# A change to a kernel

A Trainium2 kernel in Tile for eight cores. Each change is traced through the code before it is run; then its result is given, and at the end why.

## The inputs

From the reference program:

~~~python
kernel_name = 'mk_xattn_ffn_d1_seqx_r4_37f202'
~~~

The reference program's inputs, by name, type and shape, before any split over the cores:

~~~text
x: bfloat16 [8, 112, 256]
ctx_1024: bfloat16 [8, 375, 256]
L0_ffn_gate_w: bfloat16 [256, 8]
L0_ffn_w1: bfloat16 [8, 256, 1024]
L0_ffn_b1: bfloat16 [8, 1024]
L0_ffn_w2: bfloat16 [8, 1024, 256]
L0_ffn_b2: bfloat16 [8, 256]
~~~

## The kernel

This version passes the check below.

~~~python
from concourse import mybir
from concourse.replica_groups import CoreAddress, get_dma_mask_from_physical, logical_to_physical_core_id
F32 = mybir.dt.float32
F16 = mybir.dt.float16
BF = mybir.dt.bfloat16
U32 = mybir.dt.uint32
I32 = mybir.dt.int32
ACTF = mybir.ActivationFunctionType
OP = mybir.AluOpType
AX = mybir.AxisListType
T, D, V, E, FF = 112, 256, 375, 8, 1024
NB, JB = 3, 16
CAP = NB * JB
NB2 = 4
MW = 2 * NB * JB + 2
VP, VJ = 125, 3
G = E + 1
EPS = 1e-5
NARM = 512
ALL8 = ("core_a", "core_b", "hbm")
def input_shard_spec():
    return {
        "x": (ALL8, None, None),
        "ctx_1024": (ALL8, None, None),
        "L0_ffn_w1": (ALL8, None, None),
        "L0_ffn_b1": (ALL8, None),
        "L0_ffn_w2": (ALL8, None, None),
        "L0_ffn_b2": (ALL8, None),
    }
def peer_masks(chip, node):
    phys = [logical_to_physical_core_id(8 * chip + r, node) for r in range(8)]
    return [get_dma_mask_from_physical(phys[r], phys[0]) for r in range(1, 8)]
def kernel(tc, ins, outs):
    nc = tc.nc
    x_in, ctx_in = ins["x"], ins["ctx_1024"]
    gw_in = ins["L0_ffn_gate_w"]
    w1_in, b1_in, w2_in, b2_in = (ins["L0_ffn_" + n] for n in ("w1", "b1", "w2", "b2"))
    out = outs[0]
    pe, dve, act, pool = nc.tensor, nc.vector, nc.scalar, nc.gpsimd
    with (
        tc.sbuf_pool(name="sb", bufs=1) as sb,
        tc.psum_pool(name="psH", bufs=3) as psH,
        tc.psum_pool(name="psY", bufs=3) as psY,
        tc.psum_pool(name="psC", bufs=1) as psC,
    ):
        recv = sb.tile([128, E, MW], BF, name="recv")
        recv_t = recv[:, :, :2 * CAP].rearrange("p r (k i j) -> p r k i j", k=2, i=NB)
        recv2 = sb.tile([128, E, 2, NB2, JB], BF, name="recv2")
        yr2 = sb.tile([128, NB2, D], BF, name="yrb")
        every2 = sb.tile([T, E, D], BF, name="every2")
        yr = [sb.tile([128, D], BF, name=f"yr{i}") for i in range(NB)]
        near = sb.tile([T, 3, D], BF, name="near")
        far = sb.tile([T, 4, D], BF, name="far")
        shared = [recv[:], *[t[:] for t in yr], near[:], far[:], recv2[:], yr2[:], every2[:]]
        def dummies(n, ps=psY, cols=512):
            d_ps = ps.tile([128, 512], F32, name="d_ps", tag="y" if ps is psY else "h")
            for _ in range(n):
                pe.matmul(d_ps[:, :cols], lhsT=zeros[:, :128], rhs=zeros[:, :cols], start=True, stop=True)
        with (
            tc.collective(replica_groups=[list(range(8))], shared_outs=shared, sems=NB + 6) as cc,
            tc.manual_schedule(),
        ):
            x_sb = sb.tile([T, D], BF, name="x_sb")
            nc.sync.dma_start(out=x_sb[:], in_=x_in[0])
            ctx = sb.tile([VP, VJ, D], BF, name="ctx")
            nc.scalar.dma_start(out=ctx[:], in_=ctx_in[0].rearrange("(p j) d -> p j d", j=VJ))
            gw = sb.tile([128, 2, E], BF, name="gw")
            nc.sync.dma_start(out=gw[:], in_=gw_in[:, :].rearrange("(k p) e -> p k e", p=128))
            b1r = sb.tile([8, 128], BF, name="b1r")
            nc.sync.dma_start(out=b1r[:], in_=b1_in[0].rearrange("(c p) -> c p", p=128))
            b2r = sb.tile([1, D], BF, name="b2r")
            nc.sync.dma_start(out=b2r[:], in_=b2_in[:, :])
            w1 = sb.tile([128, 2, FF], BF, name="w1")
            nc.sync.dma_start(out=w1[:], in_=w1_in[0].rearrange("(k p) f -> p k f", p=128))
            w2 = sb.tile([128, 8, D], BF, name="w2")
            nc.sync.dma_start(out=w2[:], in_=w2_in[0].rearrange("(c p) d -> p c d", p=128))
            act.preload_act_table_set("natural_log_exp_and_others")
            zeros = sb.tile([128, 512], BF, name="zeros")
            dve.memset(zeros[:], 0.0)
            avg = sb.tile([128, 128], BF, name="avg")
            dve.memset(avg[:], 1.0 / D)
            ident = sb.tile([128, 128], BF, name="ident")
            pool.memset(ident[:], 1.0)
            pool.affine_select(out=ident[:], in_=ident[:], compare_op=OP.is_equal, fill=0.0,
                               base=0, pattern=[[-1, 128]], channel_multiplier=1)
            identh = sb.tile([128, 128], F16, name="identh")
            dve.tensor_copy(out=identh[:], in_=ident[:])
            mhalf = sb.tile([T, 1], F32, name="mhalf")
            dve.memset(mhalf[:], -0.5)
            ones_h = sb.tile([1, 128], F16, name="ones_h")
            dve.memset(ones_h[:], 1.0)
            ones_t = sb.tile([T, 128], F16, name="ones_t")
            dve.memset(ones_t[:], 1.0)
            ones_b = sb.tile([1, 128], BF, name="ones_b")
            dve.memset(ones_b[:], 1.0)
            gg = sb.tile([128, 2, 2, G], F16, name="gg")
            dve.memset(gg[:, :, 0, E:G], 1.0 / D)
            dve.memset(gg[:, :, 1, E:G], 0.0)
            utri = sb.tile([T, T], F16, name="utri")
            pool.memset(utri[:], 1.0)
            pool.affine_select(out=utri[:], in_=utri[:], compare_op=OP.is_ge, fill=0.0,
                               base=0, pattern=[[1, T]], channel_multiplier=-1)
            iota_e = sb.tile([T, E], U32, name="iota_e")
            pool.iota(iota_e[:], pattern=[[1, E]], base=0, channel_multiplier=0)
            base_e = sb.tile([1, E], F16, name="base_e")
            pool.iota(base_e[:], pattern=[[128, E]], base=0, channel_multiplier=0,
                      allow_small_or_imprecise_dtypes=True)
            dummies(6)
            st1 = sb.tile([T, 6], F32, name="st1")
            dve.bn_stats(out=st1[:], in_=x_sb[:])
            mv1 = sb.tile([T, 2], F32, name="mv1")
            dve.bn_aggr(out=mv1[:], in_=st1[:])
            xch = sb.tile([T, D], F16, name="xch")
            dve.tensor_scalar(out=xch[:], in0=x_sb[:], scalar1=mv1[:, 0:1], scalar2=None, op0=OP.subtract)
            xcl = sb.tile([T, D], F16, name="xcl")
            dve.scalar_tensor_tensor(out=xcl[:], in0=x_sb[:], scalar=mv1[:, 0:1], in1=xch[:],
                                     op0=OP.subtract, op1=OP.subtract)
            nmx1 = sb.tile([T, 1], F32, name="nmx1")
            rs1 = sb.tile([T, 1], F32, name="rs1")
            pool.tensor_scalar(out=rs1[:], in0=mv1[:, 1:2], scalar1=EPS, scalar2=None, op0=OP.add)
            pool.tensor_tensor(out=rs1[:], in0=rs1[:], in1=mhalf[:], op=OP.pow)
            nrs1 = sb.tile([T, 1], F32, name="nrs1")
            pool.tensor_scalar(out=nrs1[:], in0=rs1[:], scalar1=-1.0, scalar2=None, op0=OP.mult)
            pool.tensor_scalar(out=nmx1[:], in0=mv1[:, 0:1], scalar1=-1.0, scalar2=None, op0=OP.mult)
            iota_s = sb.tile([T, NB, E, JB], F16, name="iota_s")
            pool.iota(iota_s[:], pattern=[[JB, NB], [128, E], [1, JB]], base=1, channel_multiplier=0,
                      allow_small_or_imprecise_dtypes=True)
            ctxT = sb.tile([128, 2, VJ, VP], BF, name="ctxT")
            cps = [psH.tile([128, VJ, 128], BF, name="c_ps", tag="h") for _ in range(2)]
            xh_ps = psC.tile([128, 2, T], F16, name="xh_ps", tag="c0")
            for k in range(2):
                for j in range(VJ):
                    pe.transpose(cps[k][:, j, :VP], ctx[:, j, k * 128:(k + 1) * 128], ident[:VP, :VP])
                if k == 0:
                    for kk in range(2):
                        pe.transpose(xh_ps[:, kk, :], xch[:, kk * 128:(kk + 1) * 128], identh[:T, :T])
            gm_ps = psY.tile([128, E], F32, name="gm_ps", tag="y")
            for k in range(2):
                pe.matmul(gm_ps[:], lhsT=avg[:], rhs=gw[:, k, :], start=(k == 0), stop=(k == 1))
            xl_ps = psC.tile([128, 2, T], F16, name="xl_ps", tag="c1")
            for k in range(2):
                pe.transpose(xl_ps[:, k, :], xcl[:, k * 128:(k + 1) * 128], identh[:T, :T])
            dve.tensor_copy(out=ctxT[:, 0, :, :], in_=cps[0][:, :, :VP])
            act.copy(out=ctxT[:, 1, :, :], in_=cps[1][:, :, :VP])
            xhT = sb.tile([128, 2, T], F16, name="xhT")
            dve.tensor_copy(out=xhT[:], in_=xh_ps[:])
            xlT = sb.tile([128, 2, T], F16, name="xlT")
            act.copy(out=xlT[:], in_=xl_ps[:])
            s_ps = psH.tile([T, VJ, VP], F32, name="s_ps", tag="h")
            for n, (lhs, k) in enumerate(((xhT, 0), (xhT, 1), (xlT, 0), (xlT, 1))):
                pe.matmul(s_ps[:], lhsT=lhs[:, k, :], rhs=ctxT[:, k, :, :], start=(n == 0), stop=(n == 3))
            gc = sb.tile([128, 2, E], F32, name="gc")
            dve.tensor_tensor(out=gc[:], in0=gw[:], in1=gm_ps[:, None, :].broadcast_to([128, 2, E]), op=OP.subtract)
            dve.tensor_copy(out=gg[:, :, 0, :E], in_=gc[:])
            dve.tensor_tensor(out=gg[:, :, 1, :E], in0=gc[:], in1=gg[:, :, 0, :E], op=OP.subtract)
            cg_ps = psY.tile([VP, VJ, 2, G], F32, name="cg_ps", tag="y")
            for j in range(VJ):
                for k in range(2):
                    pe.matmul(cg_ps[:, j, :, :], lhsT=ctxT[:, k, j, :], rhs=gg[:, k, :, :], start=(k == 0), stop=(k == 1))
            xg_ps = psY.tile([T, 2, G], F32, name="xg_ps", tag="y")
            for k in range(2):
                pe.matmul(xg_ps[:], lhsT=xhT[:, k, :], rhs=gg[:, k, :, :], start=(k == 0), stop=False)
            for k in range(2):
                pe.matmul(xg_ps[:, 0, :], lhsT=xlT[:, k, :], rhs=gg[:, k, 0, :], start=False, stop=(k == 1))
            dummies(3, psH)
            nmx = sb.tile([T, 1], F32, name="nmx")
            junk = sb.tile([T, VJ, VP], BF, name="junk")
            dve.tensor_scalar(out=junk[:], in0=s_ps[:], scalar1=nrs1[:], scalar2=3.0e38,
                              op0=OP.mult, op1=OP.min, accum_out=nmx[:])
            prob = sb.tile([T, VJ, VP], F16, name="prob")
            ssum = sb.tile([T, 1], F32, name="ssum")
            act.activation(out=prob[:], in_=s_ps[:], func=ACTF.Exp, bias=nmx[:], scale=rs1[:], accum_out=ssum[:])
            cg = sb.tile([VP, VJ, G], F32, name="cg")
            dve.tensor_reduce(out=cg[:], in_=cg_ps[:].rearrange("p j h g -> p j g h"), op=OP.add, axis=AX.X)
            cgh = sb.tile([VP, VJ, G], F16, name="cgh")
            dve.tensor_copy(out=cgh[:], in_=cg[:])
            cgl = sb.tile([VP, VJ, G], F16, name="cgl")
            dve.tensor_tensor(out=cgl[:], in0=cg[:], in1=cgh[:], op=OP.subtract)
            xl = sb.tile([T, G], F32, name="xl")
            dve.tensor_reduce(out=xl[:], in_=xg_ps[:].rearrange("p h g -> p g h"), op=OP.add, axis=AX.X)
            pT_ps = psC.tile([VP, VJ, T], F16, name="pT_ps", tag="c0")
            for j in range(VJ):
                pe.transpose(pT_ps[:, j, :], prob[:, j, :], identh[:T, :T])
            rsum = sb.tile([T, 1], F32, name="rsum")
            dve.reciprocal(out=rsum[:], in_=ssum[:])
            dgh = sb.tile([T, T], F16, name="dgh")
            dve.tensor_scalar(out=dgh[:], in0=identh[:T, :T], scalar1=ssum[:], scalar2=None, op0=OP.mult)
            pT = sb.tile([VP, VJ, T], F16, name="pT")
            dve.tensor_copy(out=pT[:], in_=pT_ps[:])
            lp_ps = psC.tile([T, G], F32, name="lp_ps", tag="c1")
            for n, (g, j) in enumerate([(g, j) for g in (cgh, cgl) for j in range(VJ)]):
                pe.matmul(lp_ps[:], lhsT=pT[:, j, :], rhs=g[:, j, :], start=(n == 0), stop=(n == 5))
            u_ps = psY.tile([T, D], F32, name="u_ps", tag="y")
            pe.matmul(u_ps[:], lhsT=dgh[:], rhs=x_sb[:], start=True, stop=False)
            for j in range(VJ):
                pe.matmul(u_ps[:], lhsT=pT[:, j, :], rhs=ctx[:, j, :], start=False, stop=(j == VJ - 1))
            lg = sb.tile([T, G], F32, name="lg")
            dve.scalar_tensor_tensor(out=lg[:], in0=lp_ps[:], scalar=rsum[:], in1=xl[:], op0=OP.mult, op1=OP.add)
            mx8 = sb.tile([T, 8], F32, name="mx8")
            dve.max(out=mx8[:], in_=lg[:, :E])
            d2 = sb.tile([T, 1], F32, name="d2")
            dve.tensor_scalar(out=d2[:], in0=lg[:, E:G], scalar1=lg[:, E:G], scalar2=-1.0, op0=OP.mult, op1=OP.mult)
            ix8 = sb.tile([T, 8], U32, name="ix8")
            dve.max_index(out=ix8[:], in_max=mx8[:], in_values=lg[:, :E])
            nd2 = sb.tile([T, 1], F32, name="nd2")
            dve.tensor_scalar(out=nd2[:], in0=d2[:], scalar1=EPS, scalar2=None, op0=OP.add)
            oneh = sb.tile([T, E], F16, name="oneh")
            dve.tensor_tensor(out=oneh[:], in0=iota_e[:], in1=ix8[:, 0:1].broadcast_to([T, E]), op=OP.is_equal)
            m2 = sb.tile([T, 1], F32, name="m2")
            dve.tensor_tensor(out=m2[:], in0=lg[:, E:G], in1=mv1[:, 0:1], op=OP.add)
            pos_ps = psC.tile([T, E], F32, name="pos_ps", tag="c0")
            pe.matmul(pos_ps[:], lhsT=ones_h[:, :T], rhs=base_e[:], start=True, stop=False)
            pe.matmul(pos_ps[:], lhsT=utri[:], rhs=oneh[:], start=False, stop=True)
            cnt_ps = psC.tile([128, E], F32, name="cnt_ps", tag="c1")
            pe.matmul(cnt_ps[:], lhsT=ones_t[:], rhs=oneh[:], start=True, stop=True)
            sq = sb.tile([T, D], F32, name="sq")
            vs2 = sb.tile([T, 1], F32, name="vs2")
            act.activation(out=sq[:], in_=u_ps[:], func=ACTF.Square, bias=nmx1[:], scale=rsum[:], accum_out=vs2[:])
            lnv = sb.tile([T, 1], F32, name="lnv")
            act.activation(out=lnv[:], in_=vs2[:], func=ACTF.Ln, bias=nd2[:], scale=1.0 / D)
            rs2 = sb.tile([T, 1], F32, name="rs2")
            act.activation(out=rs2[:], in_=lnv[:], func=ACTF.Exp, scale=-0.5)
            x2 = sb.tile([T, D], F32, name="x2")
            act.activation(out=x2[:], in_=u_ps[:], func=ACTF.Copy, scale=rsum[:])
            junk8 = sb.tile([T, E], F32, name="junk8")
            slot = sb.tile([T, 1], F32, name="slot")
            dve.tensor_tensor_reduce(out=junk8[:], in0=pos_ps[:], in1=oneh[:], scale=1.0, scalar=0.0,
                                     op0=OP.mult, op1=OP.add, accum_out=slot[:])
            xc2 = sb.tile([T, D], F16, name="xc2")
            dve.tensor_scalar(out=xc2[:], in0=u_ps[:], scalar1=rsum[:], scalar2=m2[:], op0=OP.mult, op1=OP.subtract)
            P = sb.tile([T, NB, E, JB], F16, name="P")
            dve.tensor_scalar(out=P[:], in0=iota_s[:], scalar1=slot[:], scalar2=rs2[:], op0=OP.is_equal, op1=OP.mult)
            msg = sb.tile([128, E, MW], BF, name="msg")
            msg_t = msg[:, :, :2 * CAP].rearrange("p r (k i j) -> p r k i j", k=2, i=NB)
            cnt8 = sb.tile([128, E], F32, name="cnt8")
            dve.max(out=cnt8[:], in_=cnt_ps[:])
            dve.tensor_copy(out=msg[:, :, 2 * CAP:], in_=cnt8[:, None, 0:1].broadcast_to([128, E, 2]))
            dummies(3, psH)
            for k in range(2):
                g_ps = psH.tile([128, NB, E, JB], F32, name="g_ps", tag="h")
                pe.matmul(g_ps[:], lhsT=xc2[:, k * 128:(k + 1) * 128], rhs=P[:], start=True, stop=True)
                dst = msg_t[:, :, k, :, :].rearrange("p e i j -> p i e j")
                if k == 0:
                    dve.tensor_copy(out=dst, in_=g_ps[:])
                else:
                    act.copy(out=dst, in_=g_ps[:])
            cc.remote_dma_broadcast_einops(recv[:], msg[:], remote_sem=cc.sems[0], rearrange="R p S f -> S p R f")
            cc.wait_inc(cc.sems[0], 16, acquire=[recv[:]])
            nb = sb.tile([T, 1], F32, name="nb")
            dve.tensor_scalar(out=nb[:], in0=mx8[:, 0:1], scalar1=rs2[:], scalar2=-1.0, op0=OP.mult, op1=OP.mult)
            wsum = sb.tile([T, 1], F32, name="wsum")
            act.activation(out=junk8[:], in_=lg[:, :E], func=ACTF.Exp, bias=nb[:], scale=rs2[:], accum_out=wsum[:])
            b1T_ps = psC.tile([128, 8], BF, name="b1T_ps", tag="c1")
            pe.transpose(b1T_ps[:], b1r[:], ident[:8, :8])
            b1T = sb.tile([128, 8], F32, name="b1T")
            dve.tensor_copy(out=b1T[:], in_=b1T_ps[:])
            wt = sb.tile([T, 1], F32, name="wt")
            dve.tensor_tensor(out=wsum[:], in0=wsum[:], in1=rs2[:], op=OP.mult)
            dve.reciprocal(out=wt[:], in_=wsum[:])
            act.preload_act_table(ACTF.Gelu)
            y_ps = [psY.tile([128, D], F32, name=f"y_ps{i}", tag="y") for i in range(NB)]
            for i in range(NB):
                pe.matmul(y_ps[i][:], lhsT=ones_b[:], rhs=b2r[:], start=True, stop=False)
            PT = sb.tile([128, NB, T], F16, name="PT")
            pt_ps = psC.tile([128, NB, T], F16, name="pt_ps", tag="c0")
            for i in range(NB):
                pe.transpose(pt_ps[:, i, :], P[:, i, :, :], identh[:T, :T])
            dve.tensor_copy(out=PT[:], in_=pt_ps[:])
            most = sb.tile([1, E], F32, name="most")
            dve.tensor_copy(out=most[:], in_=recv[0:1, :, 2 * CAP])
            dve.max(out=most[:], in_=most[:])
            most_i = sb.tile([1, 1], I32, name="most_i")
            dve.tensor_copy(out=most_i[:], in_=most[:, 0:1])
            hT = [sb.tile([128, NB, 128], BF, name=f"hT{c}") for c in range(8)]
            def up(c):
                h_ps = psH.tile([128, NB, E, JB], F32, name="h_ps", tag="h")
                for k in range(2):
                    pe.matmul(h_ps[:], lhsT=w1[:, k, c * 128:(c + 1) * 128],
                              rhs=recv_t[:, :, k, :, :].rearrange("p r i j -> p i r j"),
                              start=(k == 0), stop=(k == 1))
                act.activation(out=hT[c][:], in_=h_ps[:].rearrange("p i r j -> p i (r j)"),
                               func=ACTF.Gelu, bias=b1T[:, c:c + 1], scale=1.0)
            def down(c, blocks):
                for i in blocks:
                    pe.matmul(y_ps[i][:], lhsT=hT[c][:, i, :], rhs=w2[:, c, :], start=False, stop=(c == 7))
            for c in range(8):
                up(c)
                if c >= 2:
                    down(c - 2, range(NB - 1))
            for i in range(NB - 1):
                down(6, [i])
                down(7, [i])
            for c in range(8):
                down(c, [NB - 1])
            yb = [sb.tile([128, D], BF, name=f"yb{i}") for i in range(NB)]
            o_ps = psC.tile([T, D], F32, name="o_ps", tag="c1")
            for i in range(NB):
                dve.tensor_copy(out=yb[i][:], in_=y_ps[i][:])
                cc.remote_dma_broadcast_einops(yr[i][:], yb[i][:], remote_sem=cc.sems[1 + i],
                                               rearrange="R (S a) f -> S (R a) f")
                cc.wait_inc(cc.sems[1 + i], 16, acquire=[yr[i][:]])
            for i in range(NB):
                pe.matmul(o_ps[:], lhsT=PT[:, i, :], rhs=yr[i][:], start=(i == 0), stop=(i == NB - 1))
            res = sb.tile([T, D], BF, name="res")
            dve.scalar_tensor_tensor(out=res[:], in0=o_ps[:], scalar=wt[:], in1=x2[:], op0=OP.mult, op1=OP.add)
            masks = [bin(m).count("1") for m in peer_masks(0, 0)]
            for arm in tc.SwitchCoreId([mybir.EngineType.Pool, mybir.EngineType.SP], n=NARM):
                rank = arm.logical % 8
                if rank == 0:
                    nc.sync.dma_start(out=out[0], in_=res[:])
                    cc.wait_inc(cc.sems[NB + 1], sum(masks[:3]), acquire=[near[:]])
                    nc.sync.dma_start(out=out[1:4, :, :].rearrange("r p f -> p r f"), in_=near[:])
                    cc.wait_inc(cc.sems[NB + 2], sum(masks[3:]), acquire=[far[:]])
                    nc.sync.dma_start(out=out[4:, :, :].rearrange("r p f -> p r f"), in_=far[:])
                else:
                    phys = logical_to_physical_core_id(arm.logical - rank, arm.node_id_4)
                    to = CoreAddress.from_physical(phys)
                    dst = near[:, rank - 1, :] if rank < 4 else far[:, rank - 4, :]
                    cc.remote_dma(dst, res[:], remote_sem=cc.sems[NB + 1 + rank // 4], pid=to.pnc,
                                  routing_id=to.rid, dma_engine_mask=get_dma_mask_from_physical(arm.pa.phys, phys))
            over = nc.values_load(most_i[0:1, 0:1])
            with tc.If(over > CAP):
                base = sb.tile([T, D], F32, name="base")
                dve.scalar_tensor_tensor(out=base[:], in0=o_ps[:], scalar=wt[:], in1=x2[:], op0=OP.mult, op1=OP.add)
                iota2 = sb.tile([T, NB2, E, JB], F16, name="iota2")
                pool.iota(iota2[:], pattern=[[JB, NB2], [128, E], [1, JB]], base=CAP + 1, channel_multiplier=0,
                          allow_small_or_imprecise_dtypes=True)
                P2 = sb.tile([T, NB2, E, JB], F16, name="P2")
                dve.tensor_scalar(out=P2[:], in0=iota2[:], scalar1=slot[:], scalar2=rs2[:],
                                  op0=OP.is_equal, op1=OP.mult)
                msg2 = sb.tile([128, E, 2, NB2, JB], BF, name="msg2")
                for k in range(2):
                    g_ps = psH.tile([128, NB2, E, JB], F32, name="g2_ps", tag="h")
                    pe.matmul(g_ps[:], lhsT=xc2[:, k * 128:(k + 1) * 128], rhs=P2[:], start=True, stop=True)
                    dve.tensor_copy(out=msg2[:, :, k, :, :].rearrange("p e i j -> p i e j"), in_=g_ps[:])
                cc.remote_dma_broadcast_einops(recv2[:].rearrange("p r k i j -> p r (k i j)"),
                                               msg2[:].rearrange("p s k i j -> p s (k i j)"),
                                               remote_sem=cc.sems[NB + 3], rearrange="R p S f -> S p R f")
                cc.wait_inc(cc.sems[NB + 3], 16, acquire=[recv2[:]])
                PT2 = sb.tile([128, NB2, T], F16, name="PT2")
                pt_ps = psC.tile([128, NB2, T], F16, name="pt2_ps", tag="c0")
                for i in range(NB2):
                    pe.transpose(pt_ps[:, i, :], P2[:, i, :, :], identh[:T, :T])
                dve.tensor_copy(out=PT2[:], in_=pt_ps[:])
                y2_ps = [psY.tile([128, 2, D], F32, name=f"y2_ps{i}", tag="y") for i in range(2)]
                hT2 = [sb.tile([128, NB2, 128], BF, name=f"hTb{c}") for c in range(8)]
                for c in range(8):
                    h_ps = psH.tile([128, NB2, E, JB], F32, name="h2_ps", tag="h")
                    for k in range(2):
                        pe.matmul(h_ps[:], lhsT=w1[:, k, c * 128:(c + 1) * 128],
                                  rhs=recv2[:, :, k, :, :].rearrange("p r i j -> p i r j"),
                                  start=(k == 0), stop=(k == 1))
                    act.activation(out=hT2[c][:], in_=h_ps[:].rearrange("p i r j -> p i (r j)"),
                                   func=ACTF.Gelu, bias=b1T[:, c:c + 1], scale=1.0)
                for i in range(NB2):
                    pe.matmul(y2_ps[i // 2][:, i % 2, :], lhsT=ones_b[:], rhs=b2r[:], start=True, stop=False)
                    for c in range(8):
                        pe.matmul(y2_ps[i // 2][:, i % 2, :], lhsT=hT2[c][:, i, :], rhs=w2[:, c, :],
                                  start=False, stop=(c == 7))
                yb2 = sb.tile([128, NB2, D], BF, name="yb2")
                for i in range(2):
                    dve.tensor_copy(out=yb2[:, 2 * i:2 * i + 2, :], in_=y2_ps[i][:])
                cc.remote_dma_broadcast_einops(yr2[:].rearrange("p i d -> p (i d)"),
                                               yb2[:].rearrange("p i d -> p (i d)"), remote_sem=cc.sems[NB + 4],
                                               rearrange="R (S a) f -> S (R a) f")
                cc.wait_inc(cc.sems[NB + 4], 16, acquire=[yr2[:]])
                o2_ps = psY.tile([T, D], F32, name="o2_ps", tag="y")
                for i in range(NB2):
                    pe.matmul(o2_ps[:], lhsT=PT2[:, i, :], rhs=yr2[:, i, :], start=(i == 0), stop=(i == NB2 - 1))
                res2 = sb.tile([T, D], BF, name="res2")
                dve.scalar_tensor_tensor(out=res2[:], in0=o2_ps[:], scalar=wt[:], in1=base[:],
                                         op0=OP.mult, op1=OP.add)
                cc.remote_dma_broadcast_einops(every2[:], res2[:], remote_sem=cc.sems[NB + 5],
                                               repeat="R p f -> S p R f")
                cc.wait_inc(cc.sems[NB + 5], 16, acquire=[every2[:]])
                nc.sync.dma_start(out=out[:, :, :].rearrange("r p f -> p r f"), in_=every2[:])
~~~

## The check

Each version is built for the chip and then run in the instruction-level simulator with its race detector on. The run must end, and the outputs must be finite and agree with the reference within bounds. A version can fail by a data race, a semaphore race, a deadlock, NaN or inf, wrong values, a read of memory that it has not written, or a refusal by the build. The simulator fills memory that was never written with NaN and refuses most reads of bytes that still belong to an earlier tile. Tile gives a tile its slot at its first write; tiles of one tag take their slots in the order in which the code first writes them, while other ready work may be reordered; a deadlock over slots is found when the kernel is built. The race detector takes semaphore waits and drains, with what follows from them, as order. Queue order serves between TensorE's matmuls and transposes, except in the row-tile case below; on another engine it does not order a compute instruction's write after an earlier compute instruction's read, whatever the distance. It also counts as data races, when nothing orders them, two engines on one PSUM bank and 32-partition quadrant, reads included; two matmuls from different row tiles of one tiling mode into one bank and quadrant; and two Pool instructions in which different Q7 cores both read or both write the same 16 partitions, the cores being counted from each operand's start partition. A wait on an engine's compute instruction covers its earlier compute instructions. Most reads of SBUF or PSUM bytes last written under another tensor's name are refused, padding included.

## Change 1, to the kernel above

~~~diff
--- before.py
+++ after.py
@@ -220,8 +220,6 @@
             act.activation(out=lnv[:], in_=vs2[:], func=ACTF.Ln, bias=nd2[:], scale=1.0 / D)
             rs2 = sb.tile([T, 1], F32, name="rs2")
             act.activation(out=rs2[:], in_=lnv[:], func=ACTF.Exp, scale=-0.5)
-            x2 = sb.tile([T, D], F32, name="x2")
-            act.activation(out=x2[:], in_=u_ps[:], func=ACTF.Copy, scale=rsum[:])
             junk8 = sb.tile([T, E], F32, name="junk8")
             slot = sb.tile([T, 1], F32, name="slot")
             dve.tensor_tensor_reduce(out=junk8[:], in0=pos_ps[:], in1=oneh[:], scale=1.0, scalar=0.0,
@@ -235,7 +233,7 @@
             cnt8 = sb.tile([128, E], F32, name="cnt8")
             dve.max(out=cnt8[:], in_=cnt_ps[:])
             dve.tensor_copy(out=msg[:, :, 2 * CAP:], in_=cnt8[:, None, 0:1].broadcast_to([128, E, 2]))
-            dummies(3, psH)
+            dummies(4, psH)
             for k in range(2):
                 g_ps = psH.tile([128, NB, E, JB], F32, name="g_ps", tag="h")
                 pe.matmul(g_ps[:], lhsT=xc2[:, k * 128:(k + 1) * 128], rhs=P[:], start=True, stop=True)
@@ -246,6 +244,8 @@
                     act.copy(out=dst, in_=g_ps[:])
             cc.remote_dma_broadcast_einops(recv[:], msg[:], remote_sem=cc.sems[0], rearrange="R p S f -> S p R f")
             cc.wait_inc(cc.sems[0], 16, acquire=[recv[:]])
+            x2 = sb.tile([T, D], F32, name="x2")
+            dve.tensor_scalar(out=x2[:], in0=u_ps[:], scalar1=rsum[:], scalar2=None, op0=OP.mult)
             nb = sb.tile([T, 1], F32, name="nb")
             dve.tensor_scalar(out=nb[:], in0=mx8[:, 0:1], scalar1=rs2[:], scalar2=-1.0, op0=OP.mult, op1=OP.mult)
             wsum = sb.tile([T, 1], F32, name="wsum")
@@ -259,13 +259,14 @@
             dve.reciprocal(out=wt[:], in_=wsum[:])
             act.preload_act_table(ACTF.Gelu)
             y_ps = [psY.tile([128, D], F32, name=f"y_ps{i}", tag="y") for i in range(NB)]
-            for i in range(NB):
-                pe.matmul(y_ps[i][:], lhsT=ones_b[:], rhs=b2r[:], start=True, stop=False)
             PT = sb.tile([128, NB, T], F16, name="PT")
             pt_ps = psC.tile([128, NB, T], F16, name="pt_ps", tag="c0")
             for i in range(NB):
                 pe.transpose(pt_ps[:, i, :], P[:, i, :, :], identh[:T, :T])
             dve.tensor_copy(out=PT[:], in_=pt_ps[:])
+            dummies(3, psH)
+            for i in range(NB):
+                pe.matmul(y_ps[i][:], lhsT=ones_b[:], rhs=b2r[:], start=True, stop=False)
             most = sb.tile([1, E], F32, name="most")
             dve.tensor_copy(out=most[:], in_=recv[0:1, :, 2 * CAP])
             dve.max(out=most[:], in_=most[:])
@@ -287,10 +288,11 @@
                 up(c)
                 if c >= 2:
                     down(c - 2, range(NB - 1))
-            for i in range(NB - 1):
-                down(6, [i])
-                down(7, [i])
-            for c in range(8):
+            down(6, range(NB - 1))
+            down(0, [NB - 1])
+            down(1, [NB - 1])
+            down(7, range(NB - 1))
+            for c in range(2, 8):
                 down(c, [NB - 1])
             yb = [sb.tile([128, D], BF, name=f"yb{i}") for i in range(NB)]
             o_ps = psC.tile([T, D], F32, name="o_ps", tag="c1")
~~~

### Trace

1. Hunks in order.
   - Hunk 1 removes the ScalarE write of `x2` from `u_ps` (psY, tag "y").
   - Hunk 2 changes `dummies(3, psH)` to `dummies(4, psH)`: one tile of tag "h", four matmuls.
   - Hunk 3 writes `x2` on VectorE from `u_ps`, after the broadcast and `cc.wait_inc(cc.sems[0], 16, ...)`.
   - Hunk 4 moves the three `b2r` matmuls on `y_ps[i]` (tag "y") below the `pt_ps` transposes and their copy, and adds `dummies(3, psH)`.
   - Hunk 5 reorders the `down` calls at the tail.

2. Hunk 1: does anything read `x2` between its old and new places? Between them stand `slot`, `xc2`, `P`, `msg`, the dummies, `g_ps` and the broadcast; none names `x2`. Its readers are `res` and, inside the `If`, `base`, both later. ScalarE loses one instruction, which carried no explicit wait. `junk8` is written by `dve.tensor_tensor_reduce` and later by `act.activation`; that pair keeps its order through Tile's dependency tracking on the tile.

3. Hunk 2: `d_ps` is `[128, 512]` F32, 2 KiB, one bank. Each matmul is `start=True, stop=True` into the same bank on TensorE, from a full-array `zeros` operand; TensorE queue order serves. Tag "h" has 3 slots and the number of tiles is unchanged here. Nobody reads `d_ps`, so its release hangs only on its matmuls.

4. Hunk 3, operands: `u_ps` [T, D] F32 in PSUM, one tensor input; `rsum` [T,1] F32 in SBUF as scalar; `x2` F32 in SBUF. `xc2` uses the same source and scalar form on VectorE. The value is u·rsum, as Copy with that scale gave.

5. Hunk 3, order: can VectorE collide with ScalarE's `Square` on the bank of `u_ps`? `sq` reads `u_ps` on ScalarE. `xc2` on VectorE already reads the same bank, and Tile serializes a same-bank pair of engines within a tensor. The new read comes after `xc2` on the same queue, and the dependency on `sq` is tracked, read against read included. Does `manual_schedule` drop this? The removed Copy was itself a ScalarE read beside `xc2`'s VectorE read of the same bank, so bank pairs had to be ordered there. Now only `Square` and the VectorE reads remain.

6. Does placing `x2` after `cc.wait_inc` form a cycle? The wait needs remote increments from all cores' `msg` broadcasts. `msg` needs `xc2`, `P`, `cnt8`, `g_ps`, and none of these needs `x2`. Even if VectorE stood behind the wait, every core would already have sent.

7. Slots of tag "y", 3 of them. First writes in order: `d_ps`(6), `gm_ps`, `cg_ps`, `xg_ps`, `u_ps`, `y_ps0`, `y_ps1`, `y_ps2`. `d_ps`, `gm_ps`, `cg_ps` take slots 0, 1, 2; `xg_ps` takes 0, `u_ps` 1, `y_ps0` 2, `y_ps1` 0, `y_ps2` 1. So `y_ps2` needs `u_ps` released, now by `x2` on VectorE. `x2` precedes it in the code and waits on nothing TensorE issues later, so the slot frees. Had `x2` been traced after the `b2r` matmuls, this would close into a cycle; it stands before `nb`, well ahead.

8. Hunk 4: are the `b2r` matmuls still first on each bank? `up(0)` comes later; `down(0, ...)` is first called at c=2. `start=True` on `y_ps[i]` clears its own bank, and each `[128, 256]` F32 tile, 1 KiB, is padded to a bank. The first `down` has `start=False` and accumulates onto the bias. Good.

9. The new `dummies(3, psH)`: tag "h" sequence is `cps0`, `cps1`, `s_ps`, `d_ps`, `d_ps`, `g_ps0`, `g_ps1`, new `d_ps`, then `h_ps` of `up(0)`. The new tile is eighth: slot 1, held by `cps1`, `d_ps` (fifth), then itself. `h_ps` for c=0 takes slot 2 from `g_ps0`'s predecessor chain: sixth `g_ps0` held slot 2, read by VectorE into `msg`. All earlier holders have finished readers that do not depend on these matmuls. PSUM totals 3+3+2 = 8 banks, unchanged.

10. `pt_ps` (psC "c0") moves ahead of the `b2r` matmuls only; its predecessor `pos_ps` is released by `slot`. `b1T_ps` in "c1" is followed by `o_ps`, untouched.

11. Hunk 5, counting `down` per block. The loop gives c=0..5 for blocks 0 and 1. Then `down(6, [0,1])`, `down(0,[2])`, `down(1,[2])`, `down(7,[0,1])`, and `range(2, 8)` for block 2. Block 2 gets 0,1,2..7, each once; blocks 0 and 1 get 0..7. `stop=(c == 7)` falls last on every block. Groups lie in separate banks, so interleaving clears nothing. `hT` tiles are all written by then, each with its own name and buffer.

12. Does `yb[0]`'s copy race the block 2 matmuls? `y_ps0` is another bank than `y_ps2`, and the copy depends on `down(7,[0])`.

13. No fault follows. The riskiest access is the later read of `u_ps`, whose slot `y_ps2` takes; the line `dve.tensor_scalar(out=x2[:], in0=u_ps[:], ...)` standing before the `b2r` matmuls closes it. The forecast is a pass.

Verdict before the run: it passes the check (chance of passing: 92 in 100).

### Result

The version passed the check.

## Why change 1 passed

A near version deadlocked:

~~~text
concourse.bass_interp.DeadlockException: Deadlock detected!
Tile y_ps2_335 (needed by I-338, InstMatmult from kernel.py::261) is waiting for a slot of tag 'y' of pool 'psY' (bufs=3); all of that tag's slots are held by u_ps_266, y_ps0_333, y_ps1_334.
If the tiles on a line above must be live at the same time, raise bufs= for their tag or give some of them another tag.
Core 0, ins I-341, InstMatmult from kernel.py::265 deadlocked waiting for instruction I-338, InstMatmult from kernel.py::261 to start in instruction I-341
Core 0, ins I-342, InstMatmult from kernel.py::265 deadlocked waiting for instruction I-341, InstMatmult from kernel.py::265 to start in instruction I-342
[cut]
~~~

From that version to this one:

~~~diff
--- before.py
+++ after.py
@@ -245,4 +245,6 @@
             cc.remote_dma_broadcast_einops(recv[:], msg[:], remote_sem=cc.sems[0], rearrange="R p S f -> S p R f")
             cc.wait_inc(cc.sems[0], 16, acquire=[recv[:]])
+            x2 = sb.tile([T, D], F32, name="x2")
+            dve.tensor_scalar(out=x2[:], in0=u_ps[:], scalar1=rsum[:], scalar2=None, op0=OP.mult)
             nb = sb.tile([T, 1], F32, name="nb")
             dve.tensor_scalar(out=nb[:], in0=mx8[:, 0:1], scalar1=rs2[:], scalar2=-1.0, op0=OP.mult, op1=OP.mult)
@@ -258,6 +260,4 @@
             act.preload_act_table(ACTF.Gelu)
             y_ps = [psY.tile([128, D], F32, name=f"y_ps{i}", tag="y") for i in range(NB)]
-            for i in range(NB):
-                pe.matmul(y_ps[i][:], lhsT=ones_b[:], rhs=b2r[:], start=True, stop=False)
             PT = sb.tile([128, NB, T], F16, name="PT")
             pt_ps = psC.tile([128, NB, T], F16, name="pt_ps", tag="c0")
@@ -266,6 +266,6 @@
             dve.tensor_copy(out=PT[:], in_=pt_ps[:])
             dummies(3, psH)
-            x2 = sb.tile([T, D], F32, name="x2")
-            dve.tensor_scalar(out=x2[:], in0=u_ps[:], scalar1=rsum[:], scalar2=None, op0=OP.mult)
+            for i in range(NB):
+                pe.matmul(y_ps[i][:], lhsT=ones_b[:], rhs=b2r[:], start=True, stop=False)
             most = sb.tile([1, E], F32, name="most")
             dve.tensor_copy(out=most[:], in_=recv[0:1, :, 2 * CAP])
~~~

The tightest place is tag "y" of `psY` (3 slots). In first-write order, `y_ps2` is the third tile after `u_ps`, so it needs the slot of `u_ps`, which is free only once every reader is done. The last reader is now `dve.tensor_scalar(out=x2[:], in0=u_ps[:], ...)`, placed before `nb`; its inputs are `u_ps` and `rsum`, and nothing ahead of it on VectorE needs a matmul that comes after the `b2r` ones. So it runs, the slot frees, and the `b2r` matmuls go ahead.

In the near version the same line stood after `dve.tensor_copy(out=PT[:], in_=pt_ps[:])`, and the `b2r` loop stood before the transposes. Its message names part of that ring: `y_ps2_335` waits for a slot held by `u_ps_266`, `y_ps0_333`, `y_ps1_334`, and I-341, a transpose into `pt_ps`, waits behind I-338. The copy into `PT` needs those transposes, and `x2` stood behind that copy on VectorE (this last link is likely; the printed part of the message does not reach it).

Rule, from the message and the check's text: a tile takes its slot at its first write, and a reader that frees that slot must not depend on work behind that write. This version moved both ends: `x2` up, `b2r` down. Either move alone is not run.

On a chip. No chip run of this version is shown, and a pass in the simulator leaves that open.

The trace in hindsight. Step 7 decided it: it listed the "y" tiles and found `y_ps2` waiting on `u_ps`, which the message's holders confirm. Its remark that tracing `x2` after the `b2r` matmuls "would close into a cycle" holds for the near version, where the copy into `PT` also stood between; as a general claim it is too broad, since by the rule above `x2` after the `b2r` matmuls closes no ring unless something ahead of it on VectorE waits behind them (that order is not run). The recount of tag "h" agrees: the new `d_ps` is the eighth tile, and `up(0)` takes the ninth. Banks are 3 + 3 + 2 = 8, and each block gets `down` 0 to 7 once. The pass settles in the simulator the read of `u_ps` beside `Square` (step 5) and the tail order (step 11).

To carry over. When the last reader of a PSUM tile moves later, or to another engine, follow the tag's first writes to the tile that finds all of that tag's slots held, this one's among them, and check that the reader waits, by data or by its engine's queue, on nothing behind that tile's first write.
